# Layer 2 start-up rescheduled: value-projection banks and pacing, first-row products, guard maximum, selector set-up

A Trainium2 kernel in raw Bass, reviewed for correctness before it was run.

## The reference

~~~python
import numpy as np
import jax
import jax.numpy as jnp
def _softmax(x, axis=-1):
    return jax.nn.softmax(x, axis=axis)
def _gelu(x):
    return jax.nn.gelu(x, approximate=True)
def _silu(x):
    return jax.nn.silu(x)
def _sigmoid(x):
    return jax.nn.sigmoid(x)
def _layernorm(x, axis=-1, eps=1e-05):
    m = jnp.mean(x, axis=axis, keepdims=True)
    v = jnp.var(x, axis=axis, keepdims=True)
    return (x - m) / jnp.sqrt(v + eps)
def _scatter_add(tgt, idx, src, axis=0):
    return tgt.at[idx].add(src)
def _segment_sum(src, seg, n):
    return jax.ops.segment_sum(src, seg, n)
kernel_name = 'mk_adj_resnorm_d4_adj_r2_4a8c3d'
def setup_inputs(seed: int=0):
    np.random.seed(seed)
    _w = jnp.asarray
    def _rec_inputs():
        import jax
        import jax.numpy as jnp
        _gk = jax.random.key(seed)
        x = -0.006082 + 1.001 * jax.random.normal(jax.random.fold_in(_gk, 1), (1354, 64), jnp.float32)
        _a = jax.random.bernoulli(jax.random.fold_in(_gk, 2), 0.00295421, (1354, 1354))
        _a = jnp.logical_or(_a, jnp.swapaxes(_a, -1, -2))
        _a = jnp.logical_or(_a, jnp.eye(1354, dtype=bool))
        adj = _a.astype(jnp.int32)
        return (x, adj)
    x, adj = _rec_inputs()
    def _L0_gnn_setup():
        import jax, jax.numpy as jnp
        import numpy as np
        NEG_SLOPE = 0.01
        key = jax.random.key(seed)
        ks = jax.random.split(key, 5)
        N, D_IN, D_OUT = (512, 64, 64)
        node_feats = jax.random.normal(ks[0], (N, D_IN), dtype=jnp.float32)
        fc_w = jax.random.normal(ks[1], (2 * D_IN, D_OUT), dtype=jnp.float32) * (1.0 / np.sqrt(2 * D_IN))
        fc_b = jnp.zeros((D_OUT,), dtype=jnp.float32)
        attn_w = jax.random.normal(ks[2], (D_OUT, 1), dtype=jnp.float32) * (1.0 / np.sqrt(D_OUT))
        attn_b = jnp.zeros((1,), dtype=jnp.float32)
        adj = jax.random.randint(ks[3], (N, N), 0, 2, dtype=jnp.int64)
        return {'node_feats': node_feats, 'fc_w': fc_w, 'fc_b': fc_b, 'attn_w': attn_w, 'attn_b': attn_b, 'adj': adj}
    _L0_gnn_all = _L0_gnn_setup()
    _L0_gnn_in = {k: v for k, v in _L0_gnn_all.items() if k in ('fc_w', 'fc_b', 'attn_w', 'attn_b')}
    del _L0_gnn_all
    def _L1_gnn_setup():
        import jax, jax.numpy as jnp
        import numpy as np
        N = 8192
        D = 64
        key = jax.random.key(seed)
        kx, ka = jax.random.split(key)
        x = jax.random.normal(kx, (N, D), dtype=jnp.float32)
        adj = jax.random.randint(ka, (N, N), 0, 2, dtype=jnp.int32)
        return {'x': x, 'adj': adj}
    _L1_gnn_all = _L1_gnn_setup()
    _L1_gnn_in = {k: v for k, v in _L1_gnn_all.items() if k in ()}
    del _L1_gnn_all
    def _L2_gnn_setup():
        import jax, jax.numpy as jnp
        import numpy as np
        N = 1024
        ATOM_D = 64
        H = 8
        NB = 8
        D = ATOM_D * H
        NEG_SLOPE = 0.2
        key = jax.random.key(seed)
        ks = jax.random.split(key, 12)
        inp = {'atom_embeddings': jax.random.normal(ks[0], (N, ATOM_D), dtype=jnp.float32), 'edges': jax.random.randint(ks[1], (N, N), -1, NB, dtype=jnp.int32), 'Qw': jax.random.normal(ks[2], (ATOM_D, D), dtype=jnp.float32) / np.sqrt(ATOM_D), 'Qb': jnp.zeros((D,), dtype=jnp.float32), 'Kw': jax.random.normal(ks[3], (ATOM_D, D), dtype=jnp.float32) / np.sqrt(ATOM_D), 'Kb': jnp.zeros((D,), dtype=jnp.float32), 'Vw': jax.random.normal(ks[4], (ATOM_D, D), dtype=jnp.float32) / np.sqrt(ATOM_D), 'Vb': jnp.zeros((D,), dtype=jnp.float32), 'a': jax.random.normal(ks[5], (NB, 2 * D, H), dtype=jnp.float32) * np.sqrt(2.0 / (2 * D + H)) * 1.414, 'Pw': jax.random.normal(ks[6], (D, ATOM_D), dtype=jnp.float32) / np.sqrt(D), 'Pb': jnp.zeros((ATOM_D,), dtype=jnp.float32)}
        return inp
    _L2_gnn_all = _L2_gnn_setup()
    _L2_gnn_in = {k: v for k, v in _L2_gnn_all.items() if k in ('Qw', 'Qb', 'Kw', 'Kb', 'Vw', 'Vb', 'a', 'Pw', 'Pb')}
    del _L2_gnn_all
    def _L3_gnn_setup():
        import jax, jax.numpy as jnp
        import numpy as np
        ALPHA = 0.2
        NEG_INF = -9000000000000000.0
        key = jax.random.key(seed)
        k1, k2, k3, k4 = jax.random.split(key, 4)
        N, F_IN, F_OUT = (512, 64, 64)
        h = jax.random.normal(k1, (N, F_IN), dtype=jnp.float32)
        adj = jax.random.randint(k2, (N, N), 0, 2, dtype=jnp.int32)
        lim_W = 1.414 * np.sqrt(6.0 / (F_IN + F_OUT))
        W = jax.random.uniform(k3, (F_IN, F_OUT), minval=-lim_W, maxval=lim_W, dtype=jnp.float32)
        lim_a = 1.414 * np.sqrt(6.0 / (2 * F_OUT + 1))
        a = jax.random.uniform(k4, (2 * F_OUT, 1), minval=-lim_a, maxval=lim_a, dtype=jnp.float32)
        return {'h': h, 'adj': adj, 'W': W, 'a': a}
    _L3_gnn_all = _L3_gnn_setup()
    _L3_gnn_in = {k: v for k, v in _L3_gnn_all.items() if k in ('W', 'a')}
    del _L3_gnn_all
    return {'x': x, 'adj': adj, 'L0_gnn_fc_w': _L0_gnn_in['fc_w'], 'L0_gnn_fc_b': _L0_gnn_in['fc_b'], 'L0_gnn_attn_w': _L0_gnn_in['attn_w'], 'L0_gnn_attn_b': _L0_gnn_in['attn_b'], 'L2_gnn_Qw': _L2_gnn_in['Qw'], 'L2_gnn_Qb': _L2_gnn_in['Qb'], 'L2_gnn_Kw': _L2_gnn_in['Kw'], 'L2_gnn_Kb': _L2_gnn_in['Kb'], 'L2_gnn_Vw': _L2_gnn_in['Vw'], 'L2_gnn_Vb': _L2_gnn_in['Vb'], 'L2_gnn_a': _L2_gnn_in['a'], 'L2_gnn_Pw': _L2_gnn_in['Pw'], 'L2_gnn_Pb': _L2_gnn_in['Pb'], 'L3_gnn_W': _L3_gnn_in['W'], 'L3_gnn_a': _L3_gnn_in['a']}
def reference(x, adj, L0_gnn_fc_w, L0_gnn_fc_b, L0_gnn_attn_w, L0_gnn_attn_b, L2_gnn_Qw, L2_gnn_Qb, L2_gnn_Kw, L2_gnn_Kb, L2_gnn_Vw, L2_gnn_Vb, L2_gnn_a, L2_gnn_Pw, L2_gnn_Pb, L3_gnn_W, L3_gnn_a):
    import jax
    import jax.numpy as jnp
    def _L0_gnn_ref(node_feats, fc_w, fc_b, attn_w, attn_b, adj):
        import jax, jax.numpy as jnp
        import numpy as np
        NEG_SLOPE = 0.01
        N = node_feats.shape[0]
        neigh = node_feats[adj]
        self_f = jnp.broadcast_to(node_feats[:, None, :], neigh.shape)
        h = jnp.concatenate([self_f, neigh], axis=-1)
        h = jax.nn.leaky_relu(h @ fc_w + fc_b, NEG_SLOPE)
        scores = (h @ attn_w)[..., 0] + attn_b[0]
        scores = jnp.where(adj != 0, scores, -jnp.inf)
        attn = jax.nn.softmax(scores, axis=1)
        return attn @ node_feats
    def _L1_gnn_ref(x, adj):
        import jax, jax.numpy as jnp
        import numpy as np
        N = 8192
        D = 64
        a = (adj == 1).astype(x.dtype)
        return jnp.matmul(a, x) + x
    def _L2_gnn_ref(atom_embeddings, edges, Qw, Qb, Kw, Kb, Vw, Vb, a, Pw, Pb):
        import jax, jax.numpy as jnp
        import numpy as np
        N = 1024
        ATOM_D = 64
        H = 8
        NB = 8
        D = ATOM_D * H
        NEG_SLOPE = 0.2
        n, d = atom_embeddings.shape
        nb, two_d, h = a.shape
        D_ = two_d // 2
        Q = atom_embeddings @ Qw + Qb
        K = atom_embeddings @ Kw + Kb
        V = atom_embeddings @ Vw + Vb
        A1 = a[:, :D_, :]
        A2 = a[:, D_:, :]
        S1 = jnp.einsum('id,kdh->ikh', Q, A1)
        S2 = jnp.einsum('jd,kdh->jkh', K, A2)
        kidx = jnp.clip(edges, 0, nb - 1)
        rows = jnp.arange(n)
        e = S1[rows[:, None], kidx] + S2[rows[None, :], kidx]
        valid = (edges >= 0)[..., None]
        e = jnp.where(valid, jax.nn.leaky_relu(e, negative_slope=NEG_SLOPE), 0.0)
        attn = jax.nn.softmax(e, axis=1)
        Vh = V.reshape(n, h, d)
        out = jnp.einsum('ijh,jhd->ihd', attn, Vh).reshape(n, h * d)
        return out @ Pw + Pb
    def _L3_gnn_ref(h, adj, W, a):
        import jax, jax.numpy as jnp
        import numpy as np
        ALPHA = 0.2
        NEG_INF = -9000000000000000.0
        F_OUT = W.shape[1]
        Wh = h @ W
        a1, a2 = (a[:F_OUT, 0], a[F_OUT:, 0])
        e = (Wh @ a1)[:, None] + (Wh @ a2)[None, :]
        e = jax.nn.leaky_relu(e, negative_slope=ALPHA)
        scores = jnp.where(adj > 0, e, jnp.float32(NEG_INF))
        attention = jax.nn.softmax(scores, axis=1)
        h_prime = attention @ Wh
        return jax.nn.elu(h_prime)
    x = _layernorm(x + _L0_gnn_ref(x, L0_gnn_fc_w, L0_gnn_fc_b, L0_gnn_attn_w, L0_gnn_attn_b, adj), axis=-1)
    x = _layernorm(x + _L1_gnn_ref(x, adj), axis=-1)
    x = _layernorm(x + _L2_gnn_ref(x, adj, L2_gnn_Qw, L2_gnn_Qb, L2_gnn_Kw, L2_gnn_Kb, L2_gnn_Vw, L2_gnn_Vb, L2_gnn_a, L2_gnn_Pw, L2_gnn_Pb), axis=-1)
    x = _layernorm(x + _L3_gnn_ref(x, adj, L3_gnn_W, L3_gnn_a), axis=-1)
    return x
_drawn_inputs = setup_inputs
def setup_inputs(seed=0):
    import zlib
    import numpy as np
    out = dict(_drawn_inputs(seed))
    spreads = {'L0_gnn_fc_b': (0.0, 0.1),
     'L2_gnn_Qb': (0.0, 0.8),
     'L2_gnn_Kb': (0.0, 0.8),
     'L2_gnn_Vb': (0.0, 0.1),
     'L2_gnn_Pb': (0.0, 0.1)}
    factors = {}
    for name, (base, spread) in spreads.items():
        noise = np.random.default_rng([zlib.crc32(name.encode()), seed]).standard_normal(out[name].shape)
        drawn = base * np.exp(spread * noise) if base else spread * noise
        out[name] = jnp.asarray(drawn.astype(out[name].dtype))
    for name, factor in factors.items():
        out[name] = (out[name] * factor).astype(out[name].dtype)
    return out
~~~

## The kernel before

This version passed the check below.

Parts that the change does not touch are left out, as marked.

~~~python
from contextlib import ExitStack
import numpy as np
import concourse.bass as bass
from concourse import mybir
from concourse.alu_op_type import AluOpType as ALU
ACT = mybir.ActivationFunctionType
F32 = mybir.dt.float32
BF16 = mybir.dt.bfloat16
I32 = mybir.dt.int32
U16 = mybir.dt.uint16
X_AXIS = mybir.AxisListType.X
P = 128
N, D = 1354, 64
T = -(-N // P)
NP = T * P
LAST = N - (T - 1) * P
H = 8
DH = H * D
EPS = 1e-5
CHUNKS = [(c, min(512, N - c)) for c in range(0, N, 512)]
PADDED = [(c, min(512, NP - c)) for c in range(0, NP, 512)]
HALF = N // 2
GROUPS = [(0, 4), (4, 8), (8, T)]
SKEW = 2
W0 = 3 * D + 1
W2 = D + 1
W3 = D + 3
STAGES = 5
EARLY = 2
TA = 7
def late_values(t):
    def reached(step):
        return min(T, EARLY + 2 * min(step, 3) + max(step - 3, 0))
    return reached(t), reached(t + 1)
def rows_of(t):
    return LAST if t == T - 1 else P
def graph_kernel(nc, x, adj, fc_w, fc_b, attn_w, attn_b, Qw, Qb, Kw, Kb, Vw, Vb, a, Pw, Pb, W, a3, out, a0_rows):
    with ExitStack() as ctx:
        def sb(name, shape, dt=F32):
            return ctx.enter_context(nc.sbuf_tensor(name, shape, dt))
        def sem(name):
            return ctx.enter_context(nc.semaphore(name))
        AT = sb("AT", [P, T, NP], BF16)
        Z = sb("Z", [P, T, N])
        Zflat = Z[:, :, :].rearrange("p t n -> p (t n)")
        AN_WORDS = T * NP // 2
        AN = Zflat[:, 0:AN_WORDS].bitcast(BF16).rearrange("p (t n) -> p t n", t=T)
        STAGE = Zflat[:, AN_WORDS:AN_WORDS + STAGES * N].bitcast(I32).rearrange("p (s n) -> p s n", s=STAGES)
        X = [sb(f"X{i}", [P, T, D]) for i in range(3)]
        X.append(X[0])
        XS = [sb(f"XS{i}", [P, T, W0], BF16) for i in range(2)]
        RES = sb("RES", [P, T, D])
        Y = sb("Y", [P, T, D])
        CEN = sb("CEN", [P, T, D])
        SQ = sb("SQ", [P, T, D])
        STAT = sb("STAT", [P, 8, T])
        XT = sb("XT", [W2, NP])
        NUMT = sb("NUMT", [W2, NP])
        TERMS = sb("TERMS", [P, N], BF16)
        PICK0 = sb("PICK0", [P, P], BF16)
        LHS1 = sb("LHS1", [P, H, NP], BF16)
        SEL = sb("SEL", [P, 2, H], BF16)
        SELF = sb("SELF", [P, 2, H])
        ROW0 = [sb(f"ROW0_{i}", [P, N]) for i in range(2)]
        VST = [sb(f"VST{i}", [P, T, W2]) for i in range(2)]
        B0 = sb("B0", [P, T, H])
        NEGC = sb("NEGC", [P, H])
        AB = Z[0:4 * H, T - 1, :]
        R1 = Z[0:4 * H, T - 2, :]
        MID = Z[0:4 * H, T - 3, :].bitcast(BF16)[:, 0:N]
        WH = sb("WH", [P, T, W3])
        BACK = WH[:, :, 0:W2]
        IDF = sb("IDF", [P, P])
        IDB = sb("IDB", [P, P], BF16)
        ONES = sb("ONES", [P, P])
        QS, KS = ROW0[0][0:W2, 0:DH], ROW0[0][0:W2, DH:2 * DH]
        VS = ROW0[1][0:W2, 0:DH]
        QKT = ROW0[1][:, DH:DH + 8 * W2].rearrange("p (c d) -> p c d", d=W2)
        VWT = VST[0][0:D, 0:H, :]
        PWS = VST[1][0:D, 0:H, 0:D]
        AW = sb("AW", [P, 8, 2, H])
        W32 = sb("W32", [W2, 4 * H])
        VP = sb("VP", [W2, DH])
        VALL = sb("VALL", [P, T, DH])
        W3S = sb("W3S", [W2, W3])
        A3 = sb("A3", [D, 2])
        WT = sb("WT", [D, D])
        WA3 = sb("WA3", [D, 2])
        FREP = sb("FREP", [D, P])
# ... lines 90 to 92 left out
        NEIGH = sb("NEIGH", [P, D])
        ATW = sb("ATW", [P, D])
        ATB = sb("ATB", [P, 1])
        PBB = sb("PBB", [P, D])
        SC = sb("SC", [P, 3, T])
        WROW = sb("WROW", [P, T])
        MX = sb("MX", [4 * H, 4])
        MXR = sb("MXR", [4 * H, P])
        G2 = sb("G2", [P, 3, 2 * H])
        RDEN = sb("RDEN", [P, T])
        NRM = sb("NRM", [P, T, D])
# ... lines 104 to 110 left out
        PS = ctx.enter_context(nc.psum_tensor("PS", [P, 8, 512], F32))
        PSflat = PS[:, :, :].rearrange("p b n -> p (b n)")
        PSN = PSflat[:, 0:3072].rearrange("p (t n) -> p t n", n=256)
        PSTR = PSflat[:, 3072:4096].bitcast(BF16)
        ACC = PSflat[:, 0:N]
        ZP = PSflat[:, 1536:1536 + N]
        MISC = PSflat[:, 3072:4096]
        def two_banks(bank, width):
            return (PS[:, bank, 0:TA * width].rearrange("p (t n) -> p t n", n=width),
                    PS[:, bank + 1, 0:(T - TA) * width].rearrange("p (t n) -> p t n", n=width),
                    lambda t: PS[:, bank + t // TA, t % TA * width:t % TA * width + width])
        VA, VB, v_block = two_banks(6, W2)
        def vall_bank(t):
            return 1 + t if t < EARLY else 6 + t % 2
        def group_bank(bank, n, width):
            tiles = GROUPS[n][1] - GROUPS[n][0]
            return PS[:, bank + n, 0:tiles * width].rearrange("p (t n) -> p t n", n=width)
        x_in, w_in, wb_in = sem("x_in"), sem("w_in"), sem("wb_in")
        adj_in = [sem(f"adj_in{t}") for t in range(T)]
        w3_zero = sem("w3_zero")
        consts, x_pad, idents, an_pads = sem("consts"), sem("x_pad"), sem("idents"), sem("an_pads")
        terms_set, sel_step, lhs_set, b1_in = sem("terms_set"), sem("sel_step"), sem("lhs_set"), sem("b1_in")
        hi_ready, mid_ready, lo_ready, r1_ready = sem("hi_ready"), sem("mid_ready"), sem("lo_ready"), sem("r1_ready")
        x0t_mm, x0t_sb, wts_mm, wts_sb = sem("x0t_mm"), sem("x0t_sb"), sem("wts_mm"), sem("wts_sb")
        fold_mm, fold_sb, hid_mm, hid_read = sem("fold_mm"), sem("fold_sb"), sem("hid_mm"), sem("hid_read")
        score_dif, score_exp = sem("score_dif"), sem("score_exp")
# ... lines 137 to 140 left out
        ab_mm, ab_sb = sem("ab_mm"), sem("ab_sb")
        b0_mm, b0_sb, mxr_ready, max_mm, guards = sem("b0_mm"), sem("b0_sb"), sem("mxr_ready"), sem("max_mm"), sem("guards")
        a0_out, row_in, v0_set, row_mm, row_sb, val_mm, vall_sb, val_sb = sem("a0_out"), sem("row_in"), sem("v0_set"), sem("row_mm"), sem("row_sb"), sem("val_mm"), sem("vall_sb"), sem("val_sb")
        val_ones, back_sb, rden_ready, num_scaled, last_mm = sem("val_ones"), sem("back_sb"), sem("rden_ready"), sem("num_scaled"), sem("last_mm")
        tiles_picked = sem("tiles_picked")
# ... lines 146 to 156 left out
        def _(sp):
# ... lines 158 to 164 left out
            sp.wait_ge(lhs_set, H)
            for n, (c, w) in enumerate(CHUNKS):
                for s, ready in enumerate((hi_ready, mid_ready, lo_ready)):
                    sp.wait_ge(ready, n + 1)
                    sp.dma_start(LHS1[96 + s:97 + s, :, c:c + w], TERMS[32 * s + 3 * H:32 * s + 4 * H, c:c + w]).then_inc(b1_in, 16)
            sp.wait_ge(hi_ready, len(CHUNKS))
            sp.dma_start(a0_rows[:, :], AB[0:H, :]).then_inc(a0_out, 16)
            sp.wait_ge(a0_out, 16)
            for h in range(1, H):
# ... lines 174 to 177 left out
            for n, (lo, hi) in enumerate(GROUPS):
                whole = min(hi, T - 1)
                sp.wait_ge(x_ready, 3 * len(GROUPS) + n + 1)
                sp.dma_start(out[lo * P:whole * P, :].rearrange("(t p) d -> p t d", p=P), Y[:, lo:whole, :]).then_inc(out_done, 16)
            sp.dma_start(out[(T - 1) * P:N, :], Y[0:LAST, T - 1, :]).then_inc(out_done, 16)
            sp.wait_ge(out_done, (len(GROUPS) + 1) * 16)
        @block.gpsimd
        def _(pool):
            count = {}
            def alone(ins, signal):
                count[signal.name] = count.get(signal.name, 0) + 1
                ins.then_inc(signal, 1)
                pool.wait_ge(signal, count[signal.name])
            alone(nc.gpsimd.memset(X[0][:, T - 1, :], 0.0), x_pad)
            alone(nc.gpsimd.memset(ONES[:, :], 1.0), idents)
            alone(nc.gpsimd.affine_select(out=IDF[:, :], in_=ONES[:, :], compare_op=ALU.is_equal, fill=0.0, base=0,
                                          pattern=[[-1, P]], channel_multiplier=1), idents)
            alone(nc.gpsimd.tensor_copy(IDB[:, :], IDF[:, :]), idents)
            alone(nc.gpsimd.memset(XT[D:W2, :], 1.0), consts)
            alone(nc.gpsimd.memset(XS[0][:, :, W0 - 1:W0], 1.0), consts)
            alone(nc.gpsimd.memset(AN[:, :, N:NP], 0.0), an_pads)
            alone(nc.gpsimd.memset(AN[:, T - 1, 0:N], 1.0), an_pads)
            for dst, weight, bias in ((QS, Qw, Qb), (KS, Kw, Kb), (VS, Vw, Vb)):
                pool.dma_start(dst[0:D, :], weight).then_inc(w_in, 16)
                pool.dma_start(dst[D:W2, :], bias.unsqueeze(0)).then_inc(w_in, 16)
            pool.dma_start(PWS[:, :, :], Pw.rearrange("(h d) o -> d h o", d=D)).then_inc(w_in, 16)
            pool.dma_start(A3[:, 0:1], a3[0:D, :]).then_inc(w_in, 16)
            pool.dma_start(A3[:, 1:2], a3[D:2 * D, :]).then_inc(w_in, 16)
            for k in range(2):
                pool.dma_start(AW[:, :, k, :], a[k].rearrange("(c p) h -> p c h", p=P)).then_inc(w_in, 16)
            pool.dma_start(PBB[:, :], Pb.partition_broadcast(P)).then_inc(pb_in, 16)
            alone(nc.gpsimd.memset(W3S[:, :], 0.0), w3_zero)
            pool.dma_start(W3S[0:D, 0:D], W).then_inc(w_in, 16)
            alone(nc.gpsimd.memset(W3S[D:W2, D:D + 1], 1.0), consts)
            alone(nc.gpsimd.memset(TERMS[96:P, :], 1.0), terms_set)
            for k in range(2):
                alone(nc.gpsimd.tensor_tensor(SELF[:, k, :], IDF[:, k * H:(k + 1) * H], IDF[:, 32 + k * H:32 + (k + 1) * H], ALU.add), sel_step)
                alone(nc.gpsimd.tensor_tensor(SEL[:, k, :], SELF[:, k, :], IDF[:, 64 + k * H:64 + (k + 1) * H], ALU.add), sel_step)
            alone(nc.gpsimd.tensor_copy(PICK0[:, :], SEL[:, 0, 0:1].to_broadcast([P, P])), terms_set)
            for n in range(4 * len(GROUPS)):
                if n == len(GROUPS):
                    pool.wait_ge(fold_mm, 1)
                    for values in VST:
                        alone(nc.gpsimd.memset(values[:, :, D:W2], 1.0), val_ones)
                if n == 2 * len(GROUPS):
                    for t in range(T):
                        pool.wait_ge(vall_sb, t + 1)
                        alone(nc.gpsimd.tensor_copy(VST[0][:, t, 0:D], VALL[:, t, 0:D]), v0_set)
                    count[num_added.name] = 1
                    pool.wait_ge(num_added, 1)
                    for h in range(H - 1):
                        pool.wait_ge(rden_ready, h + 1)
                        alone(nc.gpsimd.tensor_tensor(BACK[:, :, 0:D], BACK[:, :, 0:D], RDEN[:, :].unsqueeze(2).to_broadcast([P, T, D]), ALU.mult), num_scaled)
                        alone(nc.gpsimd.tensor_tensor(Y[:, :, :], Y[:, :, :], BACK[:, :, 0:D], ALU.add), num_added)
                lo, hi = GROUPS[n % len(GROUPS)]
                pool.wait_ge(var_ready, n + 1)
                alone(nc.gpsimd.tensor_tensor(STAT[:, 3, lo:hi], STAT[:, 2, lo:hi], STAT[:, 7, lo:hi], ALU.pow), rstd_ready)
        @block.scalar
        def _(act):
# ... lines 237 to 244 left out
            for t in range(T):
# ... lines 246 to 250 left out
                if t >= T - H:
                    h = t - (T - H)
                    act.wait_ge(sel_step, 4)
                    nc.scalar.activation(LHS1[:, h, :], SEL[:, 1, h:h + 1].to_broadcast([P, NP]), ACT.Copy).then_inc(lhs_set, 1)
                if t >= 1:
                    act.wait_ge(at_mm, t)
# ... lines 257 to 272 left out
            def xt_copy(layer, n):
                lo, hi = GROUPS[n]
                act.wait_ge(xt_mm, layer * len(GROUPS) + n + 1)
                nc.scalar.activation(XT[0:D, lo * P:hi * P], PS[0:D, 6 + n % 2, 0:(hi - lo) * P], ACT.Copy).then_inc(xt_sb, 1)
            def vall_copy(lo, hi):
                for t in range(lo, hi):
                    act.wait_ge(val_mm, t + 1)
                    nc.scalar.activation(VALL[:, t, :], PS[:, vall_bank(t), :], ACT.Copy).then_inc(vall_sb, 1)
            def ab_copy(n):
                c, w = CHUNKS[n]
                act.wait_ge(ab_mm, n + 1)
                nc.scalar.activation(AB[:, c:c + w], PS[0:4 * H, 0, 0:w], ACT.Copy)
                nc.scalar.activation(TERMS[0:32, c:c + w], PS[0:4 * H, 0, 0:w], ACT.Copy).then_inc(hi_ready, 1)
            def mid_copy(n):
                c, w = CHUNKS[n]
                act.wait_ge(r1_ready, n + 1)
                nc.scalar.activation(TERMS[32:64, c:c + w], R1[:, c:c + w], ACT.Copy).then_inc(mid_ready, 1)
            def back_copy(h):
                act.wait_ge(num_mm, h + 1)
# ... lines 292 to 296 left out
            def z0(h, t, par, reused):
                if t == 0 and reused:
                    act.wait_ge(row_in, 16 * h)
                if reused:
# ... lines 301 to 307 left out
            def sums_copy(h):
                for n, (c, w) in enumerate(CHUNKS):
                    act.wait_ge(acc_mm, 3 * h + n + 1)
                    nc.scalar.activation(NUMT[:, c:c + w], ACC[0:W2, c:c + w], ACT.Copy).then_inc(acc_sb, 1)
            def head(h, par, first, last):
                for t in range(T):
                    if t < T - 1:
                        z0(h, t + 1, par, not first)
                    elif not last:
                        z0(h + 1, 0, 1 - par, True)
                    if t == 3 and not first:
                        sums_copy(h - 1)
                    if t >= 2:
                        exp(h, t - 2)
                    elif not first:
                        exp(h - 1, T - 2 + t)
                    if t == 1 and not first:
                        val_copy(h, par)
                    if first:
                        vall_copy(*late_values(t))
                        if t == 0:
                            act.wait_ge(guards, 1)
                    if t == 5 and not first:
                        back_copy(h - 1)
            xt_copy(0, 0)
            ab_copy(0)
            xt_copy(0, 1)
            ab_copy(1)
            mid_copy(0)
            vall_copy(0, 1)
            xt_copy(0, 2)
            ab_copy(2)
            mid_copy(1)
            vall_copy(1, EARLY)
            mid_copy(2)
            for half, src in enumerate((MISC, PSflat[:, 512:])):
                act.wait_ge(row_mm, half + 1)
                nc.scalar.activation(ROW0[0][:, half * HALF:(half + 1) * HALF], src[:, 0:HALF], ACT.Copy).then_inc(row_sb, 1)
            act.wait_ge(row_sb, 2)
            act.wait_ge(a0_out, 16)
            act.wait_ge(b0_sb, 1)
            z0(0, 0, 0, False)
            act.wait_ge(val_ones, len(VST))
            head(0, 0, True, False)
            with act.Fori(0, H // 2 - 1) as pair:
                head(2 * pair + 1, 1, False, False)
                head(2 * pair + 2, 0, False, False)
            head(H - 1, 1, False, True)
            exp(H - 1, T - 2)
            exp(H - 1, T - 1)
# ... lines 358 to 370 left out
            nc.scalar.activation(S3[:, :], WH[:, :, D + 1], ACT.Exp, bias=C3[:, 1:2], scale=-0.8)
            for n, (c, w) in enumerate(CHUNKS):
                act.wait_ge(f_mm, n + 1)
                nc.scalar.activation(R3[:, c:c + w], ACC[:, c:c + w], ACT.Exp, bias=C3[:, 1:2], scale=0.8).then_inc(r3_exp, 1)
            for n, (c, w) in enumerate(CHUNKS):
                lo, hi = GROUPS[n]
                act.wait_ge(acc3_mm, n + 1)
# ... lines 378 to 381 left out
        def _(dve):
# ... lines 383 to 388 left out
            def wide(ap, n):
                return ap.unsqueeze(2).to_broadcast([P, n, D])
            def thirds(src, dst, lo, hi):
                link(nc.vector.tensor_copy(dst[:, lo:hi, 0:D], src[:, lo:hi, :]))
# ... lines 393 to 429 left out
            link(nc.vector.tensor_copy(NEIGH[:, :], PS[:, 5, 0:D]))
            nc.vector.tensor_tensor(CEN[:, :, :], PSflat[:, 3 * 512:3 * 512 + T * D].rearrange("p (t d) -> p t d", d=D), NEIGH[:, :].unsqueeze(1).to_broadcast([P, T, D]), ALU.add).then_inc(hid_read, 1)
            dve.wait_ge(hid_read, 1)
            def scores_begun():
                link(nc.vector.scalar_tensor_tensor(SQ[:, :, :], CEN[:, :, :], 0.01, CEN[:, :, :], ALU.mult, ALU.max))
                dve.wait_ge(atw_in, 32)
                link(nc.vector.tensor_tensor(CEN[:, :, :], SQ[:, :, :], ATW[:, :].unsqueeze(1).to_broadcast([P, T, D]), ALU.mult))
            def scores_ended():
                link(nc.vector.tensor_reduce(SC[:, 1, :], CEN[:, :, :], X_AXIS, ALU.add))
                link(nc.vector.tensor_scalar(SC[:, 0, :], SC[:, 1, :], ATB[:, 0:1], None, ALU.add))
                link(nc.vector.tensor_tensor(SC[:, 1, :], SC[:, 0, :], SC[:, 0, :], ALU.max))
                nc.vector.tensor_tensor(SC[:, 2, :], SC[:, 0, :], SC[:, 1, :], ALU.subtract).then_inc(score_dif, 1)
            def sums0(lo, hi):
# ... lines 443 to 448 left out
                link(nc.vector.tensor_tensor(NRM[:, lo:hi, :], NRM[:, lo:hi, :], wide(STAT[:, 6, lo:hi], n), ALU.mult))
                link(nc.vector.tensor_tensor(Y[:, lo:hi, :], NRM[:, lo:hi, :], X[0][:, lo:hi, :], ALU.add))
            def input1(lo, hi):
                link(scaled(X[1], lo, hi))
# ... lines 453 to 468 left out
            last = GROUPS[-1]
            sums0(*last)
            var_of(Y, *last)
            input1(*last)
            def sums1(lo, hi):
                dve.wait_ge(sum1_mm, hi)
                sum_thirds(NRM, lo, hi)
                link(nc.vector.scalar_tensor_tensor(Y[:, lo:hi, :], X[1][:, lo:hi, :], 2.0, NRM[:, lo:hi, :], ALU.mult, ALU.add))
            def ab_thirds(n):
                c, w = CHUNKS[n]
                dve.wait_ge(hi_ready, n + 1)
                nc.vector.tensor_tensor(R1[:, c:c + w], AB[:, c:c + w], TERMS[0:32, c:c + w], ALU.subtract).then_inc(r1_ready, 1)
                nc.vector.tensor_reduce(MX[:, n:n + 1], AB[:, c:c + w], X_AXIS, ALU.max)
                dve.wait_ge(r1_ready, n + 1)
                link(nc.vector.tensor_copy(MID[:, c:c + w], R1[:, c:c + w]))
                nc.vector.tensor_tensor(TERMS[64:96, c:c + w], R1[:, c:c + w], MID[:, c:c + w], ALU.subtract).then_inc(lo_ready, 1)
            for n, g in enumerate(GROUPS):
                sums1(*g)
                var_of(Y, *g)
                if n == 2:
                    ab_thirds(0)
                scaled(X[2], *g).then_inc(x_ready, 1)
            for n in range(1, len(CHUNKS)):
                ab_thirds(n)
            dve.wait_ge(at_hi, T)
            dve.wait_ge(lo_ready, len(CHUNKS))
            link(nc.vector.tensor_reduce(MX[:, 3:4], MX[:, 0:3], X_AXIS, ALU.max))
            nc.vector.tensor_scalar(MXR[:, :], ONES[0:4 * H, :], MX[:, 3:4], None, ALU.mult).then_inc(mxr_ready, 1)
            dve.wait_ge(b0_mm, 1)
            dve.wait_ge(pb_in, 16)
            nc.vector.tensor_copy(B0[:, :, :], PS[:, 3, 0:T * H].rearrange("p (t h) -> p t h", h=H)).then_inc(b0_sb, 1)
            nc.vector.tensor_tensor(Y[:, :, :], X[2][:, :, :], PBB[:, :].unsqueeze(1).to_broadcast([P, T, D]), ALU.add).then_inc(num_added, 1)
            dve.wait_ge(max_mm, 1)
            link(nc.vector.tensor_copy(G2[:, 0, :], PS[:, 0, 0:2 * H]))
            link(nc.vector.tensor_tensor(G2[:, 1, :], PS[:, 0, 2 * H:4 * H], G2[:, 0, :], ALU.add))
            link(nc.vector.scalar_tensor_tensor(G2[:, 2, :], G2[:, 1, :], 0.2, G2[:, 1, :], ALU.mult, ALU.max))
            link(nc.vector.tensor_tensor(G2[:, 0, 0:H], G2[:, 2, 0:H], G2[:, 2, H:2 * H], ALU.max))
            nc.vector.tensor_scalar(NEGC[:, :], G2[:, 0, 0:H], -1.0, None, ALU.mult).then_inc(guards, 1)
            dve.wait_ge(fold_sb, 1)
# ... lines 508 to 513 left out
            def leaky(h, t):
                dve.wait_ge(z_ready, h * T + t + 1)
                nc.vector.scalar_tensor_tensor(Z[:, t, :], Z[:, t, :], 0.2, Z[:, t, :], ALU.mult, ALU.max).then_inc(leaky_ready, 1)
            def inverted(h):
                dve.wait_ge(back_sb, h + 1)
                dve.wait_ge(num_added, h + 1)
                nc.vector.reciprocal(RDEN[:, :], BACK[:, :, D]).then_inc(rden_ready, 1)
            def head(h, first):
                for t in range(T):
                    pick(h, t)
                    if t > 0:
                        leaky(h, t - 1)
                    elif not first:
                        leaky(h - 1, T - 1)
                    if t == 7 and not first:
                        inverted(h - 1)
            head(0, True)
            with dve.Fori(1, H) as h:
                head(h, False)
            leaky(H - 1, T - 1)
            written = {}
            def output_step(k, n):
# ... lines 536 to 545 left out
                elif k == 2:
                    ins = nc.vector.tensor_tensor(Y[:, lo:hi, :], Y[:, lo:hi, :], NRM[:, lo:hi, :], ALU.add)
                elif k == 3:
                    ins = row_sum(Y, 0, lo, hi)
# ... lines 550 to 562 left out
            for k in range(11 + SKEW * (len(GROUPS) - 1)):
                for n in range(len(GROUPS)):
                    if 0 <= k - SKEW * n < 11:
                        output_step(k - SKEW * n, n)
            dve.wait_ge(wh_sb, len(GROUPS))
            nc.vector.tensor_reduce(MX3[:, 0:2], WH[:, 0:T - 1, D + 1:D + 3].rearrange("p t n -> p n t"), X_AXIS, ALU.max)
            link(nc.vector.tensor_reduce(MX3[:, 2:3], WH[:, 0:T - 1, D + 1], X_AXIS, ALU.min))
            nc.vector.tensor_tensor(MX3[0:LAST, 0:2], MX3[0:LAST, 0:2], WH[0:LAST, T - 1, D + 1:D + 3], ALU.max)
            link(nc.vector.tensor_tensor(MX3[0:LAST, 2:3], MX3[0:LAST, 2:3], WH[0:LAST, T - 1, D + 1:D + 2], ALU.min))
            nc.vector.scalar_tensor_tensor(MX3[:, 1:2], MX3[:, 2:3], -1.0, MX3[:, 1:2], ALU.mult, ALU.max).then_inc(max3_ready, 1)
            dve.wait_ge(max3_mm, 1)
            link(nc.vector.tensor_reduce(MX3T[:, P:P + 1], PS[0:2, 6, 0:P], X_AXIS, ALU.max))
# ... lines 575 to 579 left out
            for n, (c, w) in enumerate(CHUNKS):
                dve.wait_ge(r3_exp, n + 1)
                for t in range(T):
                    nc.vector.scalar_tensor_tensor(Z[:, t, c:c + w], R3[:, c:c + w], S3[:, t:t + 1], AT[:, t, c:c + w], ALU.max, ALU.mult).then_inc(p3_ready, 1)
            for n, (lo, hi) in enumerate(GROUPS):
                sums = group_bank(0, n, W2)
                dve.wait_ge(num3_mm, n + 1)
                link(nc.vector.reciprocal(RDEN[:, lo:hi], sums[:, :, D]))
                link(nc.vector.tensor_tensor(NRM[:, lo:hi, :], sums[:, :, 0:D], wide(RDEN[:, lo:hi], hi - lo), ALU.mult))
                nc.vector.tensor_scalar(CEN[:, lo:hi, :], NRM[:, lo:hi, :], 0.0, None, ALU.min).then_inc(elu_in, 1)
                link(nc.vector.scalar_tensor_tensor(RES[:, lo:hi, :], NRM[:, lo:hi, :], 0.0, X[3][:, lo:hi, :], ALU.max, ALU.add))
                dve.wait_ge(elu_exp, n + 1)
# ... lines 592 to 595 left out
        def _(pe):
# ... lines 597 to 607 left out
            pe.wait_ge(x1_rows, 1)
            mm(PS[:, 5, 0:D], X1R[:, :], FC2[:, :], start=True, stop=True).then_inc(hid_mm, 1)
            def adj_transposed(it):
                pe.wait_ge(an_ready, it + 1)
# ... lines 612 to 635 left out
            for c in range(4):
                tr(PS[:, 6, c * W2:(c + 1) * W2], QS[:, c * P:(c + 1) * P], IDF[0:W2, 0:W2])
                tr(PS[:, 7, c * W2:(c + 1) * W2], KS[:, c * P:(c + 1) * P], IDF[0:W2, 0:W2])
            for h in range(H):
                tr(PS[0:D, h // 4, h % 4 * W2:(h % 4 + 1) * W2], VS[:, h * D:(h + 1) * D], IDF[0:W2, 0:W2])
            tr(PS[0:D, 2, 0:D], W3S[0:D, 0:D], IDF[0:D, 0:D]).then_inc(wts_mm, 1)
            pe.wait_ge(wts_sb, 1)
            for half in range(2):
                for c in range(4):
                    mm(PS[0:W2, 3, half * 2 * H:(half + 1) * 2 * H], QKT[:, 4 * half + c, :],
                       AW[:, 4 * half + c, :, :].rearrange("p k h -> p (k h)"), start=c == 0, stop=c == 3)
            mm(PS[0:D, 3, 64:66], WT[:, :], A3[:, :], start=True, stop=True)
            for h in range(H):
                ins = mm(PS[0:W2, 6, h * D:(h + 1) * D], VWT[:, h, :], PWS[:, h, :], start=True, stop=True)
            ins.then_inc(fold_mm, 1)
            pe.wait_ge(fold_sb, 1)
            pe.wait_ge(x_ready, len(GROUPS))
            with pe.Fori(0, 2) as group:
                for u in range(4):
                    sums(4 * group + u, 3 * D, sum1_mm)
            def x_transposed(layer, src, n):
                lo, hi = GROUPS[n]
                pe.wait_ge(x_ready, len(GROUPS) * (layer + 1) + n + 1)
                if n == 2:
                    pe.wait_ge(xt_sb, len(GROUPS) * layer + 1)
                for t in range(lo, hi):
                    ins = tr(PS[0:D, 6 + n % 2, (t - lo) * P:(t - lo + 1) * P], src[:, t, :], IDF[:, :])
                ins.then_inc(xt_mm, 1)
            def ab(n):
                c, w = CHUNKS[n]
                pe.wait_ge(xt_sb, n + 1)
                if n > 0:
                    pe.wait_ge(hi_ready, n)
                mm(PS[0:4 * H, 0, 0:w], W32[:, :], XT[:, c:c + w], start=True, stop=True).then_inc(ab_mm, 1)
            def b0(lo, hi):
                for t in range(lo, hi):
                    ins = mm(PS[:, 3, t * H:(t + 1) * H], XT[:, t * P:(t + 1) * P], W32[:, 2 * H:3 * H], start=True, stop=True)
                return ins
            def values(lo, hi):
                for t in range(lo, hi):
                    if t >= EARLY + 2:
                        pe.wait_ge(vall_sb, t - 1)
                    mm(PS[:, vall_bank(t), :], XT[:, t * P:(t + 1) * P], VP[:, :], start=True, stop=True).then_inc(val_mm, 1)
            def row_of_first(half):
                dst = MISC if half == 0 else PSflat[:, 512:]
                for c in range(0, HALF, 512):
                    w = min(512, HALF - c)
                    ins = mm(dst[:, c:c + w], PICK0[:, :], TERMS[:, half * HALF + c:half * HALF + c + w], start=True, stop=True)
                ins.then_inc(row_mm, 1)
            sums(8, 3 * D, sum1_mm)
            x_transposed(0, X[2], 0)
            sums(9, 3 * D, sum1_mm)
            ab(0)
            sums(10, 3 * D, sum1_mm)
            x_transposed(0, X[2], 1)
            ab(1)
            b0(0, 8)
            values(0, 1)
            x_transposed(0, X[2], 2)
            ab(2)
            b0(8, T).then_inc(b0_mm, 1)
            values(1, EARLY)
            pe.wait_ge(mxr_ready, 1)
            mm(PS[:, 0, 0:4 * H], MXR[:, :], IDF[0:4 * H, 0:4 * H], start=True, stop=True).then_inc(max_mm, 1)
            def z1(h, t):
                for c, w in CHUNKS:
                    ins = mm(ZP[:, c:c + w], LHS1[:, bass.ds(h, 1), t * P:(t + 1) * P].rearrange("p a n -> p (a n)"),
                             TERMS[:, c:c + w], start=True, stop=True)
                ins.then_inc(z1_mm, 1)
            def weigh(h, t, par, first):
                k = rows_of(t)
                if first:
                    pe.wait_ge(v0_set, t + 1)
                elif t == 0:
                    pe.wait_ge(val_sb, h)
                pe.wait_ge(p_ready, h * T + t + 1)
                for n, (c, w) in enumerate(CHUNKS):
                    if t == 0 and not first:
                        pe.wait_ge(acc_sb, 3 * (h - 1) + n + 1)
                    ins = mm(ACC[0:W2, c:c + w], VST[par][0:k, t, :], Z[0:k, t, c:c + w], start=t == 0, stop=t == T - 1)
                    if t == T - 1:
                        ins.then_inc(acc_mm, 1)
                    if n == len(CHUNKS) - 1 and t < T - 1:
                        ins.then_inc(p_used, 1)
                if t == T - 1:
                    pe.sem_inc(p_used, 1)
            def sums_back(h):
                pe.wait_ge(acc_sb, 3 * h + 3)
                for t in range(T):
                    ins = tr(v_block(t), NUMT[:, t * P:(t + 1) * P], IDF[0:W2, 0:W2])
                ins.then_inc(num_mm, 1)
            def head(h, par, first, last):
                for t in range(T):
                    pe.wait_ge(z_ready, h * T + t + 1)
                    if t < T - 1:
                        z1(h, t + 1)
                    elif not last:
                        z1(h + 1, 0)
                    if last and t >= 7:
                        if t == 7:
                            weigh(h, 4, par, first)
                        weigh(h, t - 2, par, first)
                    elif t >= 3:
                        weigh(h, t - 3, par, first)
                    elif not first:
                        weigh(h - 1, T - 3 + t, 1 - par, False)
                    if first:
                        values(*late_values(t))
                    if t == 4 and not first:
                        sums_back(h - 1)
            pe.wait_ge(mid_ready, len(CHUNKS))
            pe.wait_ge(lo_ready, len(CHUNKS))
            row_of_first(0)
            pe.wait_ge(vall_sb, EARLY)
            row_of_first(1)
            pe.wait_ge(b0_sb, 1)
            pe.wait_ge(b1_in, 3 * len(CHUNKS) * 16)
            z1(0, 0)
            pe.wait_ge(row_sb, 2)
            head(0, 0, True, False)
            pe.wait_ge(v0_set, T)
            with pe.Fori(0, H // 2 - 1) as pair:
                head(2 * pair + 1, 1, False, False)
                head(2 * pair + 2, 0, False, False)
            head(H - 1, 1, False, True)
            weigh(H - 1, T - 2, 1, False)
            weigh(H - 1, T - 1, 1, False)
            for n, (lo, hi) in enumerate(GROUPS):
                pe.wait_ge(acc_sb, 3 * (H - 1) + n + 1)
                for t in range(lo, hi):
                    ins = tr(PS[:, 3 + n, (t - lo) * W2:(t - lo + 1) * W2], NUMT[:, t * P:(t + 1) * P], IDF[0:W2, 0:W2])
                ins.then_inc(last_mm, 1)
            def features3(n):
                lo, hi = GROUPS[n]
                pe.wait_ge(xt_sb, len(GROUPS) + n + 1)
                for t in range(lo, hi):
                    ins = mm(PS[:, 3 + n, (t - lo) * W3:(t - lo + 1) * W3], XT[:, t * P:(t + 1) * P], W3S[:, :], start=True, stop=True)
                ins.then_inc(wh_mm, 1)
            def f_row(n):
                c, w = CHUNKS[n]
                mm(ACC[:, c:c + w], FREP[:, :], XT[0:D, c:c + w], start=True, stop=True).then_inc(f_mm, 1)
            def weigh3(n, lo, hi):
                c, w = CHUNKS[n]
                for t in range(lo, hi):
                    k = rows_of(t)
                    pe.wait_ge(p3_ready, n * T + t + 1)
                    ins = mm(ZP[0:W2, c:c + w], WH[0:k, t, 0:W2], Z[0:k, t, c:c + w], start=t == 0, stop=t == T - 1)
                if hi == T:
                    ins.then_inc(acc3_mm, 1)
# ... lines 785 to 791 left out
            f_row(0)
            pe.wait_ge(wh_sb, len(GROUPS))
            pe.wait_ge(max3_ready, 1)
            tr(PS[0:2, 6, 0:P], MX3[:, 0:2], IDF[:, :]).then_inc(max3_mm, 1)
            pe.wait_ge(max3_ready, 2)
            mm(PS[:, 6, 0:2], MX3T[:, 0:P], IDF[0:2, 0:2], start=True, stop=True).then_inc(max3_mm, 1)
            f_row(1)
            f_row(2)
            def group3_back(n):
                lo, hi = GROUPS[n]
                pe.wait_ge(acc3_sb, n + 1)
                pe.wait_ge(r3_exp, len(CHUNKS))
                for t in range(lo, hi):
                    ins = tr(PS[:, n, (t - lo) * W2:(t - lo + 1) * W2], NUMT[:, t * P:(t + 1) * P], IDF[0:W2, 0:W2])
                ins.then_inc(num3_mm, 1)
            weigh3(0, 0, T)
# ... lines 808 to 814 left out
_INS = ['x', 'adj', 'L0_gnn_fc_w', 'L0_gnn_fc_b', 'L0_gnn_attn_w', 'L0_gnn_attn_b', 'L2_gnn_Qw', 'L2_gnn_Qb',
        'L2_gnn_Kw', 'L2_gnn_Kb', 'L2_gnn_Vw', 'L2_gnn_Vb', 'L2_gnn_a', 'L2_gnn_Pw', 'L2_gnn_Pb', 'L3_gnn_W', 'L3_gnn_a']
def kernel(**inputs):
# ... lines 818 to 821 left out
    for name in _INS:
        arr = np.ascontiguousarray(inputs[name])
        arrays[f"in_{name}_dram"] = arr
        args.append(nc.dram_tensor(f"in_{name}_dram", arr.shape, mybir.dt.from_np(arr.dtype), kind="ExternalInput").ap())
    args.append(nc.dram_tensor("out_dram", (N, D), F32, kind="ExternalOutput").ap())
    args.append(nc.dram_tensor("a0_rows_dram", (H, N), F32, kind="Internal").ap())
# ... lines 828 to 831 left out
~~~

## The change

The change shortens the serial start of the graph-attention layer. Value projections are spread one per step over the first head instead of being bunched, and only tile 0 keeps a special PSUM bank. The first half of head 0's row is multiplied as soon as two chunks of terms are split. The chunk maxima move behind the low-term writes, the guard product moves later on the tensor engine, and the selector matrices are built earlier on GpSimd.

~~~diff
--- before.py
+++ after.py
@@ -25,14 +25,9 @@
 W0 = 3 * D + 1
 W2 = D + 1
 W3 = D + 3
 STAGES = 5
-EARLY = 2
 TA = 7
-def late_values(t):
-    def reached(step):
-        return min(T, EARLY + 2 * min(step, 3) + max(step - 3, 0))
-    return reached(t), reached(t + 1)
 def rows_of(t):
     return LAST if t == T - 1 else P
 def graph_kernel(nc, x, adj, fc_w, fc_b, attn_w, attn_b, Qw, Qb, Kw, Kb, Vw, Vb, a, Pw, Pb, W, a3, out, a0_rows):
     with ExitStack() as ctx:
@@ -120,9 +115,9 @@
                     PS[:, bank + 1, 0:(T - TA) * width].rearrange("p (t n) -> p t n", n=width),
                     lambda t: PS[:, bank + t // TA, t % TA * width:t % TA * width + width])
         VA, VB, v_block = two_banks(6, W2)
         def vall_bank(t):
-            return 1 + t if t < EARLY else 6 + t % 2
+            return 1 if t == 0 else 6 + t % 2
         def group_bank(bank, n, width):
             tiles = GROUPS[n][1] - GROUPS[n][0]
             return PS[:, bank + n, 0:tiles * width].rearrange("p (t n) -> p t n", n=width)
         x_in, w_in, wb_in = sem("x_in"), sem("w_in"), sem("wb_in")
@@ -196,8 +191,11 @@
             alone(nc.gpsimd.memset(XT[D:W2, :], 1.0), consts)
             alone(nc.gpsimd.memset(XS[0][:, :, W0 - 1:W0], 1.0), consts)
             alone(nc.gpsimd.memset(AN[:, :, N:NP], 0.0), an_pads)
             alone(nc.gpsimd.memset(AN[:, T - 1, 0:N], 1.0), an_pads)
+            for k in range(2):
+                alone(nc.gpsimd.tensor_tensor(SELF[:, k, :], IDF[:, k * H:(k + 1) * H], IDF[:, 32 + k * H:32 + (k + 1) * H], ALU.add), sel_step)
+                alone(nc.gpsimd.tensor_tensor(SEL[:, k, :], SELF[:, k, :], IDF[:, 64 + k * H:64 + (k + 1) * H], ALU.add), sel_step)
             for dst, weight, bias in ((QS, Qw, Qb), (KS, Kw, Kb), (VS, Vw, Vb)):
                 pool.dma_start(dst[0:D, :], weight).then_inc(w_in, 16)
                 pool.dma_start(dst[D:W2, :], bias.unsqueeze(0)).then_inc(w_in, 16)
             pool.dma_start(PWS[:, :, :], Pw.rearrange("(h d) o -> d h o", d=D)).then_inc(w_in, 16)
@@ -209,11 +207,8 @@
             alone(nc.gpsimd.memset(W3S[:, :], 0.0), w3_zero)
             pool.dma_start(W3S[0:D, 0:D], W).then_inc(w_in, 16)
             alone(nc.gpsimd.memset(W3S[D:W2, D:D + 1], 1.0), consts)
             alone(nc.gpsimd.memset(TERMS[96:P, :], 1.0), terms_set)
-            for k in range(2):
-                alone(nc.gpsimd.tensor_tensor(SELF[:, k, :], IDF[:, k * H:(k + 1) * H], IDF[:, 32 + k * H:32 + (k + 1) * H], ALU.add), sel_step)
-                alone(nc.gpsimd.tensor_tensor(SEL[:, k, :], SELF[:, k, :], IDF[:, 64 + k * H:64 + (k + 1) * H], ALU.add), sel_step)
             alone(nc.gpsimd.tensor_copy(PICK0[:, :], SEL[:, 0, 0:1].to_broadcast([P, P])), terms_set)
             for n in range(4 * len(GROUPS)):
                 if n == len(GROUPS):
                     pool.wait_ge(fold_mm, 1)
@@ -322,10 +317,11 @@
                     elif not first:
                         exp(h - 1, T - 2 + t)
                     if t == 1 and not first:
                         val_copy(h, par)
+                    if first and t < T - 2:
+                        vall_copy(t + 2, t + 3)
                     if first:
-                        vall_copy(*late_values(t))
                         if t == 0:
                             act.wait_ge(guards, 1)
                     if t == 5 and not first:
                         back_copy(h - 1)
@@ -337,9 +333,8 @@
             vall_copy(0, 1)
             xt_copy(0, 2)
             ab_copy(2)
             mid_copy(1)
-            vall_copy(1, EARLY)
             mid_copy(2)
             for half, src in enumerate((MISC, PSflat[:, 512:])):
                 act.wait_ge(row_mm, half + 1)
                 nc.scalar.activation(ROW0[0][:, half * HALF:(half + 1) * HALF], src[:, 0:HALF], ACT.Copy).then_inc(row_sb, 1)
@@ -477,12 +472,12 @@
             def ab_thirds(n):
                 c, w = CHUNKS[n]
                 dve.wait_ge(hi_ready, n + 1)
                 nc.vector.tensor_tensor(R1[:, c:c + w], AB[:, c:c + w], TERMS[0:32, c:c + w], ALU.subtract).then_inc(r1_ready, 1)
-                nc.vector.tensor_reduce(MX[:, n:n + 1], AB[:, c:c + w], X_AXIS, ALU.max)
                 dve.wait_ge(r1_ready, n + 1)
                 link(nc.vector.tensor_copy(MID[:, c:c + w], R1[:, c:c + w]))
                 nc.vector.tensor_tensor(TERMS[64:96, c:c + w], R1[:, c:c + w], MID[:, c:c + w], ALU.subtract).then_inc(lo_ready, 1)
+                link(nc.vector.tensor_reduce(MX[:, n:n + 1], AB[:, c:c + w], X_AXIS, ALU.max))
             for n, g in enumerate(GROUPS):
                 sums1(*g)
                 var_of(Y, *g)
                 if n == 2:
@@ -490,9 +485,8 @@
                 scaled(X[2], *g).then_inc(x_ready, 1)
             for n in range(1, len(CHUNKS)):
                 ab_thirds(n)
             dve.wait_ge(at_hi, T)
-            dve.wait_ge(lo_ready, len(CHUNKS))
             link(nc.vector.tensor_reduce(MX[:, 3:4], MX[:, 0:3], X_AXIS, ALU.max))
             nc.vector.tensor_scalar(MXR[:, :], ONES[0:4 * H, :], MX[:, 3:4], None, ALU.mult).then_inc(mxr_ready, 1)
             dve.wait_ge(b0_mm, 1)
             dve.wait_ge(pb_in, 16)
@@ -672,9 +666,9 @@
                     ins = mm(PS[:, 3, t * H:(t + 1) * H], XT[:, t * P:(t + 1) * P], W32[:, 2 * H:3 * H], start=True, stop=True)
                 return ins
             def values(lo, hi):
                 for t in range(lo, hi):
-                    if t >= EARLY + 2:
+                    if t >= 3:
                         pe.wait_ge(vall_sb, t - 1)
                     mm(PS[:, vall_bank(t), :], XT[:, t * P:(t + 1) * P], VP[:, :], start=True, stop=True).then_inc(val_mm, 1)
             def row_of_first(half):
                 dst = MISC if half == 0 else PSflat[:, 512:]
@@ -693,11 +687,11 @@
             values(0, 1)
             x_transposed(0, X[2], 2)
             ab(2)
             b0(8, T).then_inc(b0_mm, 1)
-            values(1, EARLY)
-            pe.wait_ge(mxr_ready, 1)
-            mm(PS[:, 0, 0:4 * H], MXR[:, :], IDF[0:4 * H, 0:4 * H], start=True, stop=True).then_inc(max_mm, 1)
+            pe.wait_ge(mid_ready, 2)
+            pe.wait_ge(lo_ready, 2)
+            row_of_first(0)
             def z1(h, t):
                 for c, w in CHUNKS:
                     ins = mm(ZP[:, c:c + w], LHS1[:, bass.ds(h, 1), t * P:(t + 1) * P].rearrange("p a n -> p (a n)"),
                              TERMS[:, c:c + w], start=True, stop=True)
@@ -738,20 +732,23 @@
                     elif t >= 3:
                         weigh(h, t - 3, par, first)
                     elif not first:
                         weigh(h - 1, T - 3 + t, 1 - par, False)
-                    if first:
-                        values(*late_values(t))
+                    if first and t < T - 2:
+                        values(t + 2, t + 3)
                     if t == 4 and not first:
                         sums_back(h - 1)
             pe.wait_ge(mid_ready, len(CHUNKS))
             pe.wait_ge(lo_ready, len(CHUNKS))
-            row_of_first(0)
-            pe.wait_ge(vall_sb, EARLY)
+            pe.wait_ge(vall_sb, 1)
             row_of_first(1)
+            pe.wait_ge(row_sb, 1)
+            pe.wait_ge(mxr_ready, 1)
+            mm(PS[:, 0, 0:4 * H], MXR[:, :], IDF[0:4 * H, 0:4 * H], start=True, stop=True).then_inc(max_mm, 1)
             pe.wait_ge(b0_sb, 1)
             pe.wait_ge(b1_in, 3 * len(CHUNKS) * 16)
             z1(0, 0)
+            values(1, 2)
             pe.wait_ge(row_sb, 2)
             head(0, 0, True, False)
             pe.wait_ge(v0_set, T)
             with pe.Fori(0, H // 2 - 1) as pair:
~~~

## The check

The check is the build for the chip, then a run in the instruction-level simulator with its race detector on. The run must end, and the outputs must be finite and agree with the reference within bounds. The ways it can end:

A. it passes
B. a data race: two accesses to the same memory (SBUF, PSUM or DRAM) that nothing orders, a PSUM bank conflict among them
C. a semaphore race: a wait that different increments can meet, or an increment or clear that is not ordered with a wait and can change what the wait sees
D. deadlock or hang: instructions wait on each other for ever, whether the build finds the cycle, the simulator stops, or the run times out
E. NaN or inf turns up in an output or on the way
F. wrong values: finite, but they differ from the reference by more than the check allows
G. a read of memory that was never written or still holds another tile's data, or an access out of bounds
H. the build refuses the kernel: no space, an operand or instruction that the hardware rules do not allow, or a check of the builder such as low-precision accumulation
I. the chip stops the program with an error

## The review, before the run

Sizes: N=1354, T=11, three chunks of 512, 512 and 330, HALF=677. ACC is banks 0-2, ZP is banks 3-5 and MISC is banks 6-7.

**Value projections: the least trusted place.**
- The tensor engine still makes all eleven tiles. `values(0, 1)` and `values(1, 2)` make two, and `values(t + 2, t + 3)` for t=0..8 makes tiles 2..10. `val_mm` reaches 11.
- ScalarE has `vall_copy(0, 1)` in the prologue and `vall_copy(t + 2, t + 3)` for t=0..8 in the first head. These copy tiles 0 and 2..10.
- The old `vall_copy(1, EARLY)` is deleted and nothing replaces it. The hunk offsets leave no room for an unseen addition. The old code already reached exactly 11 (1+1+9), so the omitted parts hold no spare copy.
- `vall_sb` therefore ends at 10.

**What the short count does.**
- `pe.wait_ge(vall_sb, t - 1)` still passes. Tile 10 needs 9, which copies 0 and 2..9 supply. Each value matmul merely waits for the copy just before it.
- GpSimd runs `pool.wait_ge(vall_sb, t + 1)` for t=0..10. At t=1 the count of 2 comes from tile 2's copy. GpSimd then moves `VALL[:, 1, 0:D]`, which nothing ever wrote, into `VST[0]`. That is NaN in the simulator.
- At t=10 it needs 11 and gets 10, so GpSimd stops for good and `v0_set` stays at 10.
- The tensor engine finishes head 0's steps, whose weighing reaches tile 7, then stops at `pe.wait_ge(v0_set, T)`.
- `z1_mm` and `acc_mm` then stop, so VectorE and ScalarE starve. SP never sees the last `x_ready`. The run cannot end.
- The unwritten read comes earlier in time. It would be the first report only if the simulator rejects NaN at the instruction rather than in the outputs.

**PSUM banks checked.**
- Early `row_of_first(0)` writes banks 6-7. `ab(2)` has already waited for `xt_sb` 3, so every transpose copy has left them. Safe.
- Its columns 0..676 lie in chunks 0 and 1, matching `pe.wait_ge(mid_ready, 2)` and `pe.wait_ge(lo_ready, 2)`. The high terms precede these through `r1_ready`. `PICK0` and the ones rows precede through GpSimd program order and `rstd_ready`.
- `row_of_first(1)` writes banks 1-2. Bank 1 held tile 0's values and `pe.wait_ge(vall_sb, 1)` covers it. Bank 2 no longer holds a value tile.
- `values(1, 2)` writes bank 7 after `pe.wait_ge(row_sb, 1)`, so the row copy has finished reading it.
- The guard product writes bank 0 after `mxr_ready`, which follows `hi_ready` 3. The first weighing waits for exponentials that come after `guards`.
- `z1(0, 0)` takes banks 3-5 after `b0_sb`.
- By the bank-by-quadrant collision rule in the Trainium skill's PSUM page, no engine pair here is left unordered.

**VectorE maxima.** Each `MX[:, n:n + 1]` reduction is now inside `link`, so the final reduction reads finished values without the removed `lo_ready` wait. AB, R1 and MID alias Z tiles 10, 9 and 8. ScalarE rewrites those only after `row_mm` (behind `lo_ready` 3), `a0_out` and `guards`. Safe.

**Selectors.** SELF and SEL need only IDF, which `alone` has completed. `sel_step` still reaches 4 before `act.wait_ge(sel_step, 4)`. Safe.

**Prologue cycles.** ScalarE's row copies need `row_mm`, which needs `mid_ready` 3, and ScalarE supplies that beforehand. `max_mm` needs `row_sb` 1 and `mxr_ready`, neither of which needs `guards`. ScalarE's first in-head copy needs `val_mm` 3, which the tensor engine issues after `z_ready` 1. There is no cycle.

**Shapes and build.** Operand shapes and dtypes are unchanged, so a refusal is unlikely.

The fault is certain by count. Only the form of the first report is open: the hang, or the unwritten VALL tile.

A 2%, B 3%, C 1%, D 57%, E 14%, F 1%, G 20%, H 1%, I 1%.

Forecast: D

## The result

The version read memory that it had not written, or went out of bounds.

~~~text
RuntimeError: Attempt to read data for sbuf tensor VALL (id: 38) accessed memory that's uninitialized
~~~

## The repair

A later version passed the same check. Against the failing version:

~~~diff
--- before.py
+++ after.py
@@ -336,18 +336,19 @@
             mid_copy(1)
             mid_copy(2)
             for half, src in enumerate((MISC, PSflat[:, 512:])):
                 act.wait_ge(row_mm, half + 1)
                 nc.scalar.activation(ROW0[0][:, half * HALF:(half + 1) * HALF], src[:, 0:HALF], ACT.Copy).then_inc(row_sb, 1)
             act.wait_ge(row_sb, 2)
             act.wait_ge(a0_out, 16)
             act.wait_ge(b0_sb, 1)
             z0(0, 0, 0, False)
+            vall_copy(1, 2)
             act.wait_ge(val_ones, len(VST))
             head(0, 0, True, False)
             with act.Fori(0, H // 2 - 1) as pair:
                 head(2 * pair + 1, 1, False, False)
                 head(2 * pair + 2, 0, False, False)
             head(H - 1, 1, False, True)
             exp(H - 1, T - 2)
             exp(H - 1, T - 1)
             sums_copy(H - 1)
~~~

## Why

The change took value tile 1 from its old place in the prologue on both engines. On the tensor engine `values(1, EARLY)` was replaced by `values(1, 2)` after `z1(0, 0)`. On ScalarE the matching `vall_copy(1, EARLY)` was deleted with no substitute. The first head's new call, `vall_copy(t + 2, t + 3)`, begins at tile 2.

The copies that remain are these. `vall_copy(0, 1)` writes tile 0 and brings `vall_sb` to 1. In head 0, trips t=0 to 8 write tiles 2 to 10 and bring it from 1 to 10. Nothing writes `VALL[:, 1, :]`, although the tensor engine does compute tile 1 into bank 7.

GpSimd treats the semaphore as if its k-th increment meant tile k-1:

`pool.wait_ge(vall_sb, t + 1)`

Trip t=0 needs 1 and reads tile 0. Trip t=1 needs 2. ScalarE's t=0 copy in head 0 waits for `val_mm` 3, which the tensor engine reaches with `values(0, 1)`, `values(1, 2)` and its own t=0 `values(2, 3)`. That copy, of tile 2, raises `vall_sb` to 2. GpSimd is released and reads `VALL[:, 1, 0:D]`, which was never written. The simulator stops with "Attempt to read data for sbuf tensor VALL (id: 38) accessed memory that's uninitialized".

A second consequence lies later in the same GpSimd loop. Trip t=10 needs 11 and only 10 increments exist. `v0_set` would stay at 10, and `pe.wait_ge(v0_set, T)` after head 0 would never pass. The simulator stopped before that point, so this hang was not run.

The repair adds one line on ScalarE, `vall_copy(1, 2)`, after `z0(0, 0, 0, False)` and before `head(0, 0, True, False)`. It is a cure. Tile 1 now gets its data, `vall_sb` rises in the order of tiles 0 to 10, and it ends at 11. The meaning of every count is restored too: the tensor engine's `pe.wait_ge(vall_sb, t - 1)` for t=3 now means that tile 1 has left bank 7, which tile 3 reuses.

The position adds no cycle in the lines printed. The copy waits for `val_mm` 2. The tensor engine issues `values(1, 2)` straight after `z1(0, 0)`, with no wait of its own for that tile. ScalarE has already supplied both `row_sb` increments by then.

The other parts of the change have nothing to do with the fault: the moved selectors, the moved maxima, the earlier `row_of_first(0)` and the later guard product. The repair leaves them alone, and the repaired version passed.

The message names VALL but no instruction and no tile. That it was GpSimd's t=1 copy rests on the count. The body of `val_copy` is left out above, but ScalarE calls it only from head 1 on, after the GpSimd copy was released.

## On a chip

Yes, by the code: GpSimd would carry whatever bytes lie in tile 1 of VALL into `VST[0]`, then wait for an eleventh `vall_sb` increment that never comes. The Trainium skill's page on debugging hangs lists unsatisfiable semaphore waits among the causes of a hang. The chip outcome was not run.

## The review in hindsight

The review found the cause exactly: the deleted `vall_copy(1, EARLY)`, the final count of 10, and the GpSimd trip t=1 released by tile 2's copy onto "`VALL[:, 1, 0:D]`, which nothing ever wrote". It chose another letter, D, and gave G only 20%.

The step that went wrong is "It would be the first report only if the simulator rejects NaN at the instruction rather than in the outputs." The review left this open, but its forecast leaned on an unwritten read passing as a NaN value and being noticed only in the outputs, so that the hang would be reported first. The check did refuse the read itself.

The order was already in its hands. The bad read is at t=1 and the wait that cannot be met is at t=10 of the same GpSimd loop. The review itself wrote "The unwritten read comes earlier in time." What it left open was whether the check refuses such a read. A read of memory never written is a failure class of its own in the list of outcomes, so it did not need to survive to an output to count.

Its closing of the other suspicions (banks, maxima, selectors, cycles) agrees with the repair, which touches none of them.

## What to carry to other kernels

When a change re-spreads work over loop steps, list the indices that the producer makes, the copier copies and the consumer reads, and compare the three lists one by one. A counting semaphore says how many copies were made, not which; an index missing from the middle can release the next consumer on the wrong copy and leave the last wait one short. When one omission has several consequences, put them in execution order: the simulator reports the unwritten read where it happens, before a later hang.
